# A change to a kernel

A Trainium2 kernel in raw Bass. Each change is traced through the code before it is run; then its result is given, and at the end why.

## The inputs

From the reference program:

~~~python
kernel_name = 'mk_adj_ffn_d2_adj_r2_1663c5'
~~~

The reference program's inputs, by name, type and shape:

~~~text
x: float32 [128, 64, 128]
adj: int32 [64, 64]
L0_gnn_w_qkv: float32 [128, 384]
L0_gnn_ln1_g: float32 [128]
L0_gnn_ln1_b: float32 [128]
L0_gnn_ln2_g: float32 [128]
L0_gnn_ln2_b: float32 [128]
L0_gnn_w1: float32 [128, 128]
L0_gnn_b1: float32 [128]
L0_gnn_w2: float32 [128, 128]
L0_gnn_b2: float32 [128]
L0_ffn_ln1_w: float32 [128]
L0_ffn_ln2_w: float32 [128]
L0_ffn_wq: float32 [128, 128]
L0_ffn_wk: float32 [64, 128]
L0_ffn_wv: float32 [64, 128]
L0_ffn_wo: float32 [128, 128]
L0_ffn_router_w: float32 [8, 128]
L0_ffn_w1: float32 [8, 341, 128]
L0_ffn_w2: float32 [8, 128, 341]
L0_ffn_w3: float32 [8, 341, 128]
L1_gnn_W1: float32 [128, 128]
L1_gnn_W2: float32 [128, 128]
L1_gnn_W3: float32 [128, 128]
L1_ffn_Wg: float32 [128, 8]
L1_ffn_bg: float32 [8]
L1_ffn_W1: float32 [8, 128, 512]
L1_ffn_b1: float32 [8, 512]
L1_ffn_W2: float32 [8, 512, 128]
L1_ffn_b2: float32 [8, 128]
~~~

## The kernel

This version passes the check below. Parts that the changes do not touch are left out, as marked.

~~~python
from collections import namedtuple
from contextlib import ExitStack
import concourse.bass as bass
from concourse import mybir
F32 = mybir.dt.float32
BF16 = mybir.dt.bfloat16
I32 = mybir.dt.int32
ALU = mybir.AluOpType
ACT = mybir.ActivationFunctionType
AX = mybir.AxisListType
FRAMES, NODES, C = 128, 64, 128
PAIRS = FRAMES // 2
PG = 4
GROUPS = PAIRS // PG
GT = PG * 128
PB = 2 * PG
EPS_LN = 1e-5
EPS_RMS = 1e-6
H0, D0 = 8, 16
H1, KV1, D1 = 4, 2, 32
NE = 8
HID1 = 341
HID2 = 512
TILE = 256
CAP = PAIRS * 128 + TILE
HALF = TILE // 2
FULL = 2 * PAIRS * 128 // TILE - 1
# ... lines 28 to 33 stand in the diff
SPARE = (2 * SPARE_FULL + TILES - FULL + 1) // 2
TRASH = (NE + SPARE) * TILE
CH1 = [(0, 128), (128, 128), (256, 85)]
CH2 = [(128 * i, 128) for i in range(4)]
TAKEN = []
class Signal:
    def __init__(self, sem, per):
        self.sem, self.per = sem, per
    def now(self, g, j=0):
        return self.sem, (g + 3) * self.per + (j + 1)
    def before(self, g, j=None, turns=1):
        return self.sem, (g + 3 - turns) * self.per + (self.per if j is None else j + 1)
def take_semaphore(ctx, nc, name):
    sem = ctx.enter_context(nc.semaphore(name))
    TAKEN.append(sem)
    return sem
# ... lines 50 to 61 left out
def open_signals(eng, signals):
    for s in signals:
        eng.sem_inc(s.sem, 3 * s.per)
def turns(eng, first, last, body):
    with eng.Fori(first, last) as g:
# ... lines 67 to 69 left out
def skewed(eng, step, first=2, ahead=2):
# ... lines 71 to 73 left out
    with eng.Fori(first // 2, end) as turn:
# ... lines 75 to 84 left out
def runs_batch(t):
    return not isinstance(t, int) or 0 <= t < GROUPS // 2
# ... lines 87 to 89 left out
def build(nc, A, out):
    TAKEN.clear()
    with ExitStack() as ctx:
        def sb(name, shape, dt=F32):
            return ctx.enter_context(nc.sbuf_tensor(name, shape, dt))
        x = sb("x", [128, PAIRS, C])
        ident = sb("ident", [128, 128])
# ... lines 97 to 105 left out
        nobody = sb("nobody", [128, TRASH // 128, ROW])
# ... lines 107 to 123 left out
        list1, list2 = [nc.dram_tensor(f"dispatch{i}", ((NE + 1) * CAP, ROW), F32, kind="Internal").ap() for i in (1, 2)]
# ... lines 125 to 151 left out
        c = dict(ident=ident, identb=identb, half=half, rev=rev, tri=tri, ones=ones, adj=adj, ids=ids, nobody=nobody,
# ... lines 153 to 155 left out
        T = Tables(ctx, nc)
        ahead = Ahead(ctx, nc, "ahead", max(A[n].shape[-1] for n in ("c_wall1", "c_wall2")))
        with ExitStack() as attention_ctx:
            sizes = dict(s=1024, pt=1024, v0=1088, v1=1088, y=GT, yT=GT, sq=GT, fT=GT)
            common = {n: attention_ctx.enter_context(nc.sbuf_tensor("common_" + n, [128, size], F32)) for n, size in sizes.items()}
# ... lines 161 to 169 left out
def norm_stats(dve, src, st, mv, ve, bn, agg, vs, g, eps, gate, waits=()):
# ... lines 171 to 177 left out
    for p in range(PG):
        dve.bn_aggr(mv[:, p, :], st[:, p, :]).then_inc(agg.sem, 1)
    dve.wait_ge(*agg.now(g, PG - 1))
    dve.tensor_scalar(ve[:, :], mv[:, :, 1], eps, None, ALU.add).then_inc(vs.sem, 1)
def phase_gnn0(nc, A, x, c, banks, behind, early, attention, common):
    ident, identb, half, maskb, adj, nobody = (c[n] for n in "ident identb half maskb adj nobody".split())
    with ExitStack() as ctx:
        def sb(name, shape, dt=F32):
            return ctx.enter_context(nc.sbuf_tensor("g0_" + name, shape, dt))
        def sig(name, per=1):
            return Signal(take_semaphore(ctx, nc, "g0_" + name), per)
# ... lines 189 to 196 left out
        mv0, mv1, mv2 = [sb(f"mv{i}", [128, PG, 2]) for i in range(3)]
        ve0, ve1, ve2 = [sb(f"ve{i}", [128, PG]) for i in range(3)]
        rs0 = [sb(f"rs0{i}", [128, PG]) for i in range(2)]
        rs1, rs2 = [sb(f"rs{i}", [128, PG]) for i in (1, 2)]
# ... lines 201 to 215 left out
        masks = take_semaphore(ctx, nc, "g0_masks")
        q_zero = take_semaphore(ctx, nc, "g0_q_zero")
        v_zero = take_semaphore(ctx, nc, "g0_v_zero")
# ... lines 219 to 246 left out
        bT, bQ0, bQ1, bF, bS0, bS1, bPT, bO = banks
        x_dram = early["x_dram"]
        with nc.Block() as block:
# ... lines 250 to 265 left out
            def _(act):
                act.dma_start(ident[:, :], A["c_ident"]).then_inc(early["first"], 16)
# ... lines 268 to 280 left out
        with nc.Block() as block:
# ... lines 282 to 291 left out
            def _(pe):
                xTv = xT[:, :].rearrange("c (p f n) -> c p f n", p=PG, f=2)
                def head_T(i):
# ... lines 295 to 300 left out
                    for p in range(PG):
                        ins = pe.transpose(bT[:, 128 * p:128 * p + 128], xn[i % 4][:, p, :], ident[:, :])
# ... lines 303 to 346 left out
                def probs_T(i, p):
# ... lines 348 to 351 left out
                    for hp in range(4):
                        ins = pe.transpose(bPT[:, 128 * hp:128 * hp + 128],
                                           s[:, p % 2, 2 * hp:2 * hp + 2, :].rearrange("p h m -> p (h m)"), ident[:, :])
                    ins.then_inc(pe_pt.sem, 1)
                def mix(i, p, b):
                    if not runs(i):
                        return
                    pe.wait_ge(*pt_ready.now(i, p))
                    pe.wait_ge(*v_ready.now(i, 1))
                    pe.wait_ge(*o_ready.now(i, p - 1))
                    w = 2 * (D0 + 1)
                    for hp in range(4):
                        for f in range(2):
                            ins = pe.matmul(bO[64 * f:64 * f + 64, w * hp:w * hp + w],
                                            pt[:, p % 2, hp, 64 * f:64 * f + 64],
                                            vs[b][:, 2 * p + f, hp, :, :].rearrange("m h d -> m (h d)"),
                                            start=(hp == 0), stop=True, skip_group_check=True)
                    ins.then_inc(pe_o.sem, 1)
                def ffn_T(i):
# ... lines 371 to 377 left out
                    for p in range(PG):
                        ins = pe.transpose(bT[:, 128 * p:128 * p + 128], y1[:, p, :], ident[:, :])
# ... lines 380 to 396 left out
                def step(g, b):
# ... lines 398 to 402 left out
                    mix(g, 0, b)
# ... lines 404 to 406 left out
                    mix(g, 1, b)
# ... lines 408 to 410 left out
                    mix(g, 2, b)
# ... lines 412 to 414 left out
                    mix(g, 3, b)
# ... lines 416 to 430 left out
            def _(act):
                def head_xT(i):
# ... lines 433 to 436 left out
                    act.activation(xT[:, :], bT[:, :], ACT.Copy).then_inc(xT_ready.sem, 1)
                def head_xn(i):
                    if not runs(i):
                        return
                    act.wait_ge(*off_ready.now(i))
                    if i > 3:
                        act.wait_ge(*t_ready.now(i - 4))
                    for p in range(PG):
                        act.activation(xn[i % 4][:, p, :], xp(i, p), ACT.Identity, bias=off[i % 2][:, p:p + 1],
                                       scale=rs0[i % 2][:, p:p + 1]).then_inc(xn_ready.sem, 1)
# ... lines 447 to 491 left out
                def ffn_T(i):
# ... lines 493 to 496 left out
                    act.activation(y1T[:, :], bT[:, :], ACT.Copy).then_inc(y1T_ready.sem, 1)
# ... lines 498 to 505 left out
                def step(g, b):
# ... lines 507 to 520 left out
                    head_xn(g + 2)
# ... lines 522 to 538 left out
            def _(dve):
# ... lines 540 to 565 left out
                def norm(i, p, b):
                    if not runs(i):
                        return
                    bv = bO[:, 0:H0 * (D0 + 1)].rearrange("n (h d) -> n h d", h=H0)
                    dve.wait_ge(*pe_o.now(i, p))
                    dve.wait_ge(*o_ready.now(i, p - 2))
                    dve.reciprocal(rc[:, p % 2, :], bv[:, :, D0]).then_inc(rc_ready.sem, 1)
                    dve.wait_ge(*rc_ready.now(i, p))
                    if p == 0:
                        dve.wait_ge(*y1m.before(i, turns=2))
                    m = rc[:, p % 2, :]
                    dve.tensor_tensor(ts[b][:, p, :].rearrange("n (h d) -> n h d", h=H0), bv[:, :, 0:D0],
                                      bass.AP(m.tensor, m.offset, [m.ap[0], [1, H0], [0, D0]]), ALU.mult)\
                       .then_inc(o_ready.sem, 1)
# ... lines 580 to 617 left out
                def step(g, b):
                    if g == -1:
                        dve.wait_ge(early["first"], 16 * 4)
                        dve.tensor_copy(identb[:, :], ident[:, :]).then_inc(masks, 1)
# ... lines 622 to 626 left out
                    norm(g - 1, 3, 1 - b)
# ... lines 628 to 630 left out
                    norm(g, 0, b)
# ... lines 632 to 634 left out
                    norm(g, 1, b)
# ... lines 636 to 638 left out
                    norm(g, 2, b)
# ... lines 640 to 642 left out
                def tail(part):
                    b = (GROUPS - 1) % 2
                    if part == 0:
                        norm(GROUPS - 1, PG - 1, b)
# ... lines 647 to 766 left out
class Routing:
    def __init__(self, ctx, nc, name, consts, state):
        def sb(n, shape, dt=F32):
            return ctx.enter_context(nc.sbuf_tensor(f"{name}_{n}", shape, dt))
        def sig(n, per=1):
            return Signal(take_semaphore(ctx, nc, f"{name}_{n}"), per)
        self.c, self.state = consts, state
        self.lg = sb("lg", [128, PB, NE])
        self.eq = sb("eq", [128, PB, NE])
        self.m = sb("m", [128, 2, PB])
        self.key = sb("key", [128, 2, PB])
        self.oh = sb("oh", [128, 2, PB, NE])
        self.both = sb("both", [128, PB, NE], BF16)
        self.d = sb("d", [128, PAIRS, NE + 1])
        self.z = sb("z", [128, PAIRS])
        self.rows = sb("rows", [128, PB + 1, NE])
        self.pick = sb("pick", [128, 2, PB, NE])
        self.posf = sb("posf", [128, 2, PB])
        self.pos = [sb(f"pos{i}", [128, 2, PB], I32) for i in range(2)]
        self.step = sig("step", 12)
        self.both_ready = sig("both_ready")
        self.d_ready = sig("d_ready", 2)
        self.e_ready = sig("e_ready")
        self.wstep = sig("wstep", 5)
        self.pstep = sig("pstep", 5)
# ... lines 792 to 798 stand in the diff
        self.tagged = sig("tagged", 2)
        self.pool_signals = [self.tagged]
    def tensor_logits(self, pe, bank, flatT, wr, half):
        lo = NE * PG * half
        for p in range(PG):
            i = pe.matmul(bank[:, lo + NE * p:lo + NE * p + NE], flatT[:, 128 * p:128 * p + 128], wr[:, :],
                          start=(p == 0 and half == 0), stop=True, skip_group_check=True)
        i.then_inc(self.pe_logits.sem, 1)
    def tensor_rank(self, pe, t, bank):
        pe.wait_ge(*self.both_ready.now(t))
        pe.wait_ge(*self.step.now(t, 0))
        r = bank[:, 64:64 + NE * (PB + 1)]
        pe.matmul(r[:, 0:NE * PB], self.c["tri"][:, :], self.both[:, :, :].rearrange("t p e -> t (p e)"),
                  start=True, stop=False, skip_group_check=True)
        for q in range(PB):
            m = self.both[:, q, :]
            i = pe.matmul(r[:, NE * (q + 1):NE * (PB + 1)], self.c["ones"][:, :],
                          bass.AP(m.tensor, m.offset, [m.ap[0], [0, PB - q], [1, NE]]),
                          start=False, stop=(q == PB - 1), skip_group_check=True)
        i.then_inc(self.pe_rank.sem, 1)
    def vector_choose(self, dve, t, bank, with_z):
        c = self.c
        def over_e(ap):
            return bass.AP(ap.tensor, ap.offset, [ap.ap[0], [1, PB], [0, NE]])
        rev = bass.AP(c["rev"], 0, [c["rev"][:, :].ap[0], [0, PB], [1, NE]])
        s = self.step
        dve.wait_ge(*self.pe_logits.now(2 * t + 1))
        bv = bank[:, 0:NE * PB].rearrange("t (p e) -> t p e", p=PB)
        if self.state.get("bias") is not None:
            b = self.state["bias"]
            dve.tensor_tensor(self.lg[:, :, :], bv, bass.AP(b, 0, [b[:, :].ap[0], [0, PB], [1, NE]]), ALU.add)\
# ... lines 830 to 862 left out
        d = self.d[:, bass.ds(t * PB, PB), :]
# ... lines 864 to 893 left out
    def vector_rows(self, dve, t, bank):
        base = self.state["base"]
        s = self.pstep
        dve.wait_ge(*self.pe_rank.now(t))
        dve.wait_ge(*s.before(t))
        b = base[:, :]
        dve.tensor_tensor(self.rows[:, :, :], bank[:, 64:64 + NE * (PB + 1)].rearrange("t (p e) -> t p e", e=NE),
                          bass.AP(b.tensor, b.offset, [b.ap[0], [0, PB + 1], [1, NE]]), ALU.add).then_inc(s.sem, 1)
        dve.wait_ge(*s.now(t, 0))
        dve.tensor_copy(base[:, :], self.rows[:, PB, :]).then_inc(s.sem, 1)
        r = self.rows[:, 0:PB, :]
        dve.tensor_tensor(self.pick[:, :, :, :].rearrange("t k p e -> t k (p e)"),
                          self.oh[:, :, :, :].rearrange("t k p e -> t k (p e)"),
                          bass.AP(r.tensor, r.offset, [r.ap[0], [0, 2], [1, PB * NE]]), ALU.mult).then_inc(s.sem, 1)
        dve.wait_ge(*s.now(t, 2))
        dve.tensor_reduce(self.posf[:, :, :], self.pick[:, :, :, :], AX.X, ALU.add).then_inc(s.sem, 1)
        dve.wait_ge(*s.now(t, 3))
        self.wait_landed(dve, t - 2)
# ... lines 912 to 918 stand in the diff
        pool.sem_inc(self.gate.sem, 1)
        pool.tensor_copy(flat[:, :, C], self.c["ids"][:, bass.ds(t * PB, PB)]).then_inc(self.tagged.sem, 1)
        pool.tensor_copy(flat[:, :, C + 1], self.key[:, 0, :]).then_inc(self.tagged.sem, 1)
    def pool_scatter(self, pool, t, first, last, flat, dest):
        pool.wait_ge(*self.pstep.now(t, 4))
        pool.wait_ge(*self.tagged.now(t, 1))
# ... lines 925 to 932 stand in the diff
class Tables:
    links = 28
    def __init__(self, ctx, nc):
        def sb(n, shape, dt=F32):
            return ctx.enter_context(nc.sbuf_tensor("tab_" + n, shape, dt))
        self.tail = sb("tail", [128, NE], I32)
        self.cneg = sb("cneg", [128, NE])
        self.ti, self.tj = sb("ti", [128, NE], I32), sb("tj", [128, NE], I32)
        self.tf, self.th = sb("tf", [128, NE]), sb("th", [128, NE])
        self.first, self.own = sb("first", [128, NE + 1]), sb("own", [128, NE + 1])
        self.step = sb("step", [128, 2, NE])
        self.left, self.cumleft = sb("left", [128, NE]), sb("cumleft", [128, NE])
        self.cm, self.cum = sb("cm", [128, NE, NE]), sb("cum", [128, NE])
        self.ge, self.go = sb("ge", [128, TILES, NE]), sb("go", [128, TILES, NE])
# ... lines 947 to 949 left out
    def signals(self, ctx, nc, name):
        self.chain, self.filled = [take_semaphore(ctx, nc, f"{name}_{n}") for n in ("chain", "filled")]
    def vector(self, dve, c, base, counted):
# ... lines 953 to 957 left out
        HPE = CAP // HALF
# ... lines 959 to 1008 left out
class Ahead:
    def __init__(self, ctx, nc, name, width):
        self.w = ctx.enter_context(nc.sbuf_tensor(f"{name}_w", [128, width], F32))
        self.xg = ctx.enter_context(nc.sbuf_tensor(f"{name}_xg", [128, 2, ROW], F32))
        self.probe = ctx.enter_context(nc.sbuf_tensor(f"{name}_probe", [128, 1], F32))
        self.loaded = {n: ctx.enter_context(nc.semaphore(f"{name}_{n}_loaded")) for n in ("m1", "m2")}
    def sync(self, sp, name, T, R, wall, rows_in):
        sp.wait_ge(T.chain, T.links)
        at = sp.value_load(T.table[0:1, 0, 0:1], min_val=0, max_val=(NE + 1) * (CAP // HALF) - 2)
# ... lines 1018 to 1021 left out
        sp.dma_start(self.xg[:, :, :], rows_in.rearrange("(a p) c -> a p c", p=HALF)[bass.ds(at, 2), :, :].rearrange("a p c -> p a c"))\
# ... lines 1023 to 1025 left out
def attention_parts(ctx, nc, W, x, vn, psum, banks, c, T, state, dest, early, later, common, ahead, wall):
    ident, identb, half = c["ident"], c["identb"], c["half"]
    def sb(name, shape, dt=F32):
        return ctx.enter_context(nc.sbuf_tensor("a1_" + name, shape, dt))
    def sig(name, per=1):
        return Signal(take_semaphore(ctx, nc, "a1_" + name), per)
# ... lines 1032 to 1036 left out
    st, mv = sb("st", [128, PG, 6]), sb("mv", [128, PG, 2])
# ... lines 1038 to 1055 left out
    flat = [common[n][:, 0:PB * ROW].rearrange("n (p c) -> n p c", p=PB) for n in ("v0", "v1")]
    fT = common["fT"]
    gate, act_gate = sig("gate"), sig("act_gate")
    setup = take_semaphore(ctx, nc, "a1_setup")
    R = Routing(ctx, nc, "a1r", c, state)
# ... lines 1061 to 1081 left out
    bT, bP0, bP1, bR, bS0, bS1, bO0, bO1 = banks
# ... lines 1083 to 1085 left out
    made = take_semaphore(ctx, nc, "a1_made")
# ... lines 1087 to 1115 left out
    def xt(i, p):
        return x[:, bass.ds(i * PG + p, 1), :].rearrange("p a c -> p (a c)")
# ... lines 1118 to 1121 left out
    def tensor(pe, free_S, tail):
        def head_T(i):
# ... lines 1124 to 1132 left out
            for p in range(PG):
                ins = pe.transpose(bT[:, 128 * p:128 * p + 128], h[:, p, :], ident[:, :])
# ... lines 1135 to 1147 left out
        def turned_T(i):
# ... lines 1149 to 1152 left out
            for n in range(2):
                for p in range(PG):
                    ins = pe.transpose(P_BANKS[n][:, 128 * p:128 * p + 128], r[:, p, n, :], ident[:, :])
# ... lines 1156 to 1175 left out
        def probs_T(i, u):
# ... lines 1177 to 1179 left out
            for n in range(4):
                ins = pe.transpose(S_BANKS[u][:, 128 * n:128 * n + 128],
                                   s[:, u, n, :, :].rearrange("n k m -> n (k m)"), ident[:, :])
            ins.then_inc(pe_pt.sem, 1)
        def mix(i, b):
            if not runs(i):
                return
            pe.wait_ge(*x2_ready.before(i))
            pe.wait_ge(*y_ready.before(i))
            w = KV1 * (D1 + 1)
            for u in range(2):
                pe.wait_ge(*pt_ready.now(i, u))
                for n in range(4):
                    fr = 4 * u + n
                    ins = pe.matmul(O_BANKS[fr % 2][:, w * (fr // 2):w * (fr // 2) + w], pt[:, fr, :],
                                    vs[b][:, fr, :, :].rearrange("m k d -> m (k d)"),
                                    start=(fr < 2), stop=True, skip_group_check=True)
            ins.then_inc(pe_o.sem, 1)
        def out_T(i):
# ... lines 1199 to 1205 left out
            for p in range(PG):
                ins = pe.transpose(bT[:, 128 * p:128 * p + 128], y[:, p, :, :, :].rearrange("n r k d -> n (r k d)"),
                                   ident[:, :])
# ... lines 1209 to 1217 left out
        def flat_T(i, b):
            if not runs(i):
                return
            if runs(i + 1):
                pe.wait_ge(*yT_ready.now(i + 1))
            pe.wait_ge(*flat_ready.now(i, PG - 1))
            for p in range(PG):
                ins = pe.transpose(bT[:, 128 * p:128 * p + 128], flat[b // 2][:, PG * (b % 2) + p, 0:C], ident[:, :])
            ins.then_inc(pe_fT.sem, 1)
        def logits(i, t, b):
# ... lines 1228 to 1232 left out
            R.tensor_logits(pe, bR, fT, wr, b % 2)
        def step(g, b, h):
# ... lines 1235 to 1239 left out
            if b % 2 == 0 and runs_batch(h - 2):
                R.tensor_rank(pe, h - 2, bR)
# ... lines 1242 to 1245 left out
            flat_T(g - 2, (b - 2) % 4)
# ... lines 1247 to 1252 left out
            mix(g, b % 2)
        return step
    def scalar(act, tail):
        def head_T(i):
# ... lines 1257 to 1263 left out
            act.activation(hT[:, :], bT[:, :], ACT.Copy).then_inc(hT_ready.sem, 1)
# ... lines 1265 to 1302 left out
        def out_T(i):
# ... lines 1304 to 1307 left out
            act.activation(yT[:, :], bT[:, :], ACT.Copy).then_inc(yT_ready.sem, 1)
# ... lines 1309 to 1325 left out
        def out_flat(i, t, b):
# ... lines 1327 to 1331 left out
            for p in range(PG):
                act.activation(flat[b // 2][:, PG * (b % 2) + p, 0:C], vt(i, p), ACT.Copy, scale=root[:, 2, p:p + 1]).then_inc(flat_ready.sem, 1)
        def flat_T(i):
            if not runs(i):
                return
            act.wait_ge(*pe_fT.now(i))
            act.wait_ge(*R.pe_logits.before(i))
            act.activation(fT[:, :], bT[:, :], ACT.Copy, scale=ln2w[:, 0:1]).then_inc(fT_ready.sem, 1)
        def step(g, b, h):
# ... lines 1341 to 1349 left out
            flat_T(g - 2)
# ... lines 1351 to 1359 left out
    def vector(dve, x_ready, tail):
        def head_stats(i):
            if not runs(i):
                return
            norm_stats(dve, lambda p: xt(i, p), st, mv, pin[:, 0, :], bn, part, vs_ready, i, EPS_LN, gate,
# ... lines 1365 to 1369 left out
        def head_vn(i):
# ... lines 1371 to 1373 left out
            for p in range(PG):
                dve.tensor_scalar(vt(i, p), xt(i, p), mv[:, p, 0:1], root[:, 0, p:p + 1],
# ... lines 1376 to 1417 left out
        def norm(i):
            if not runs(i):
                return
            ov = both_o[:, :, 0:2 * H1 * (D1 + 1)].rearrange("n f (h d) -> n f h d", d=D1 + 1)
            dve.wait_ge(*pe_o.now(i))
            dve.wait_ge(*y_ready.before(i))
            dve.reciprocal(rc[:, :, :], ov[:, :, :, D1]).then_inc(rc_ready.sem, 1)
            dve.wait_ge(*rc_ready.now(i))
            dve.wait_ge(*pe_yT.before(i))
            for f in range(2):
                for n in range(REP):
                    rows = slice(64 * n, 64 * n + 64)
                    m = rc[rows, f, :]
                    dve.tensor_tensor(y[64 * f:64 * f + 64, :, n, :, :],
                                      ov[rows, f, :, 0:D1].rearrange("n (p k) d -> n p k d", k=KV1),
                                      bass.AP(m.tensor, m.offset, [m.ap[0], [KV1, PG], [1, KV1], [0, D1]]), ALU.mult)\
                       .then_inc(y_ready.sem, 1)
# ... lines 1435 to 1447 left out
        def step(g, b, h):
# ... lines 1449 to 1456 left out
            if b % 2 == 0 and runs_batch(h - 2):
                R.vector_rows(dve, h - 2, bR)
# ... lines 1459 to 1464 left out
            if b % 2 == 1 and runs_batch(h - 1):
                R.vector_choose(dve, h - 1, bR, True)
# ... lines 1467 to 1469 left out
            norm(g)
            if g == 0:
                tail(4)
            out_ms(g - 1)
        return step
    def gpsimd(pool):
        def roots(g):
            if not runs_root(g):
                return
            lo, hi = (0 if runs(g + 2) else 2), (3 if runs(g - 2) else 2)
            if runs(g + 2):
                pool.wait_ge(*in_ready.now(g + 2))
                pool.wait_ge(*vn_ready.before(g + 2))
                pool.wait_ge(*h_ready.before(g + 2))
            if runs(g - 2):
                pool.wait_ge(*ms_ready.now(g - 2))
                pool.wait_ge(*flat_ready.before(g - 2))
# ... lines 1487 to 1499 stand in the diff
        act.activation(ahead.probe[:, :], ident[:, 0:1], ACT.Silu)
    def vector_end(dve):
        T.vector(dve, c, state["base"], R.pstep.now(GROUPS // 2 - 1, 4))
        R.vector_weights(dve, True)
    def gpsimd_end(pool):
        R.pool_tail(pool)
    def sync(sp):
        T.sync(sp, c, dest)
        ahead.sync(sp, "m1", T, R, wall, dest)
    return Parts(prepare_pool, prepare_dve, open_pool, open_dve, open_act, open_pe, tensor, scalar, scalar_end, vector,
                 vector_end, gpsimd, gpsimd_end, sync, hT_ready)
def phase_experts(nc, banks, c, T, state, rows_in, rows_out, wall, swiglu, name, x, late, scale, ahead):
    chunks = CH1 if swiglu else CH2
    HID = HID1 if swiglu else HID2
# ... lines 1514 to 1516 left out
    ident = c["ident"]
    with ExitStack() as ctx:
        def sb(n, shape, dt=F32):
            return ctx.enter_context(nc.sbuf_tensor(f"{name}_{n}", shape, dt))
        def sig(n, per=UN):
            return Signal(take_semaphore(ctx, nc, f"{name}_{n}"), per)
        def raw(n):
            return take_semaphore(ctx, nc, f"{name}_{n}")
        w = [ahead.w] + [sb(f"w{i}", [128, NW]) for i in range(1, UN)]
        xg = [ahead.xg] + [sb(f"xg{i}", [128, 2, ROW]) for i in range(1, UN)]
# ... lines 1527 to 1542 left out
        HPE = CAP // HALF
        bT, bY = banks[0], banks[7]
# ... lines 1545 to 1553 left out
        def sent(g, j):
            if not isinstance(g, int):
                return g * 32
            return sum(16 * halves(i, j) for i in range(g) if j < tiles_in(i))
        def here(eng, g, j):
            if j == 0 and isinstance(g, int) and g == 0:
                eng.wait_ge(ahead.loaded[name], 32)
            else:
                eng.wait_ge(loaded[j], g * 32 if j == 0 else (g + 1) * 32)
        with nc.Block() as block:
            @block.sync
            def _(sp):
                def read(g, j):
                    if j == 0 and isinstance(g, int) and g == 0:
                        return
                    at = sp.value_load(table[0:1, 0, bass.ds(g * UN + j, 1)], min_val=0, max_val=(NE + 1) * HPE - 2)
# ... lines 1570 to 1574 left out
                    sp.dma_start(xg[j][:, 0:n, :], list_halves[bass.ds(at, n), :, :].rearrange("a p c -> p a c")).then_inc(loaded[j], 16)
# ... lines 1576 to 1583 left out
            def _(pool):
                def body(g):
                    for j in range(tiles_in(g)):
# ... lines 1587 to 1589 left out
                        for t in range(halves(g, j)):
                            pool.indirect_dma_start(
                                out=rows_out, out_offset=bass.IndirectOffsetOnAxis(ap=dsti[j][:, t:t + 1], axis=0),
                                in_=yb[j][:, t, :], in_offset=None).then_inc(stored[j], 16)
# ... lines 1594 to 1596 left out
                for j in range(UN):
                    pool.wait_ge(stored[j], sent(TURNS, j))
            @block.tensor
            def _(pe):
                open_signals(pe, [pe_x, pe_up, pe_down])
                def x_T(g, j):
# ... lines 1603 to 1606 left out
                    for t in range(halves(g, j)):
                        i = pe.transpose(bT[:, 128 * t:128 * t + 128], xg[jj][:, t, 0:C], ident[:, :])
# ... lines 1609 to 1635 left out
                def body(g, first=False, last=False):
                    n = tiles_in(g)
                    for j in range(n):
                        up(g, j)
                        if not (last and j == n - 1):
# ... lines 1641 to 1646 left out
                for g in range(LIKE, TURNS):
                    body(g, last=g == TURNS - 1)
                down(TURNS - 1, LAST - 1)
            @block.scalar
            def _(act):
                open_signals(act, [xT_ready, act_done])
                def x_T(g, j):
# ... lines 1654 to 1656 left out
                    if scale is None:
                        act.activation(xT[j % 2][:, 0:rows], bT[:, 0:rows], ACT.Copy).then_inc(xT_ready.sem, 1)
                    else:
                        act.activation(xT[j % 2][:, 0:rows], bT[:, 0:rows], ACT.Copy, scale=scale[:, 0:1]).then_inc(xT_ready.sem, 1)
                def body(g, last=False):
                    n = tiles_in(g)
                    for j in range(n):
# ... lines 1664 to 1677 left out
                        if not (last and j == n - 1):
# ... lines 1679 to 1681 left out
                for g in range(LIKE, TURNS):
                    body(g, last=g == TURNS - 1)
            @block.vector
            def _(dve):
# ... lines 1686 to 1697 left out
                def late_add(g, j):
                    xt = x[:, bass.ds(g * UN + j, 1), :]
                    dve.tensor_tensor(xt, xt, late[:, bass.ds(g * UN + j, 1), :], ALU.add)
# ... lines 1701 to 1715 left out
                def where(g, j):
                    here(dve, g, j)
                    if not isinstance(g, int) or g > 0:
                        dve.wait_ge(stored[j], sent(g, j))
# ... lines 1720 to 1726 left out
                def stored_before(g, j):
                    gg = g - 1 if j < 0 else g
                    if not isinstance(gg, int) or gg > 0:
                        dve.wait_ge(stored[j % UN], sent(gg, j % UN))
# ... lines 1731 to 1738 left out
class Combine:
    def __init__(self, ctx, nc, name, state, rows, depth=2):
# ... lines 1741 to 1743 left out
        self.landed = [take_semaphore(ctx, nc, f"{name}_landed{i}") for i in range(depth)]
        self.mixed = Signal(take_semaphore(ctx, nc, f"{name}_mixed"), 2 * PG)
        self.gate = take_semaphore(ctx, nc, f"{name}_gate")
        self.dve_signals = [self.mixed]
    def fetch(self, eng, turn):
        for b in range(self.depth):
            g = turn * self.depth + b
            if not isinstance(turn, int) or turn > 0:
                eng.wait_ge(*self.mixed.before(g, turns=self.depth))
            eng.sem_inc(self.gate, 1)
            for k in range(2):
                eng.dma_start(self.ys[b][:, k, :, :], self.rows[:, k, bass.ds(g * PG, PG), :]).then_inc(self.landed[b], 16)
    def vector_mix(self, dve, g, b, x):
        w = self.state["w"]
        dve.wait_ge(self.landed[b], (g - b) * (32 // self.depth) + 32)
        for k in range(2):
            if k:
                dve.wait_ge(*self.mixed.now(g, PG - 1))
            for p in range(PG):
                xt = x[:, bass.ds(g * PG + p, 1), :].rearrange("p a c -> p (a c)")
                dve.scalar_tensor_tensor(out=xt, in0=self.ys[b][:, k, p, :], scalar=w[:, k, bass.ds(g * PG + p, 1)], in1=xt,
                                         op0=ALU.mult, op1=ALU.add).then_inc(self.mixed.sem, 1)
def phase_gnn1(nc, W, x, banks, c, T, state1, rows1, state2, dest, ahead, wall):
    ident, identb, half, adj = c["ident"], c["identb"], c["half"], c["adj"]
    with ExitStack() as ctx:
        def sb(name, shape, dt=F32):
            return ctx.enter_context(nc.sbuf_tensor("g1_" + name, shape, dt))
        def sig(name, per=1):
            return Signal(take_semaphore(ctx, nc, "g1_" + name), per)
        w1, w2, w3, wg, bg = (W[n] for n in "w1 w2 w3 wg bg".split())
        mask = sb("mask", [128, NODES], BF16)
        st, mv = sb("st", [128, 2, PG, 6]), sb("mv", [128, 2, PG, 2])
        ve, rs = sb("ve", [128, 2, PG]), sb("rs", [128, 2, PG])
        xn = sb("xn", [128, PG, C])
        xT = sb("xT", [128, GT])
        h1, h2 = sb("h1", [128, GT]), sb("h2", [128, GT])
        h3 = sb("h3", [128, PG, C + 1])
        e0 = sb("e0", [128, PG, NODES])
        e1 = sb("e1", [128, PG, NODES])
        mx = sb("mx", [128, PG])
        s = sb("s", [128, PG, NODES])
        pr = sb("pr", [128, PG, 2, NODES])
# ... lines 1786 to 1792 stand in the diff
        T.signals(ctx, nc, "g1t")
        M = Combine(ctx, nc, "g1c", state1, rows1)
        bn, part, vs = [sig("bn0", PG), sig("bn1", PG)], [sig("part0", PG), sig("part1", PG)], [sig("vs0"), sig("vs1")]
        xn_ready, h3_ready = sig("xn_ready", PG), sig("h3_ready")
        e_steps = sig("e_steps", 3)
        rc_ready, o_ready, x3_ready = sig("rc_ready", 2), sig("o_ready", PG), sig("x3_ready")
        flat_ready = sig("flat_ready", PG)
        gate = sig("gate")
        dve_signals = bn + part + vs + [xn_ready, e_steps, rc_ready, x3_ready, flat_ready]\
            + R.dve_signals + M.dve_signals
        xT_ready, h12_ready, p_ready, pt_ready, fT_ready = sig("xT_ready"), sig("h12_ready", 2), sig("p_ready", 2), sig("pt_ready"), sig("fT_ready")
        own_ready = sig("own_ready", 2)
        act_signals = [xT_ready, h12_ready, h3_ready, own_ready, p_ready, pt_ready, o_ready, fT_ready] + R.act_signals
# ... lines 1806 to 1809 left out
        bT, bH1, bH2, bH3, bE, bO0, bO1, bR = banks
# ... lines 1811 to 1830 left out
        def xt(i, p):
            return x[:, bass.ds(i * PG + p, 1), :].rearrange("p a c -> p (a c)")
        with nc.Block() as block:
            @block.tensor
            def _(pe):
                def head_T(i):
# ... lines 1837 to 1840 left out
                    for p in range(PG):
                        ins = pe.transpose(bT[:, 128 * p:128 * p + 128], xn[:, p, :], ident[:, :])
# ... lines 1843 to 1866 left out
                def probs_T(i):
                    if not runs(i):
                        return
                    pe.wait_ge(*o_ready.before(i))
                    pe.wait_ge(*p_ready.now(i, 1))
                    for p in range(PG):
                        ins = pe.transpose(bE[:, 128 * p:128 * p + 128], pr[:, p, :, :].rearrange("n f m -> n (f m)"), ident[:, :])
                    ins.then_inc(pe_pt.sem, 1)
                def mix(i):
                    if not runs(i):
                        return
                    pe.wait_ge(*o_ready.before(i))
                    pe.wait_ge(*pt_ready.now(i))
                    pe.wait_ge(*h3_ready.now(i))
                    for u, bank in enumerate([bO0, bO1]):
                        for n in range(2):
                            p = 2 * u + n
# ... lines 1884 to 1897 stand in the diff
                        return
                    pe.wait_ge(*fT_ready.now(i))
                    if b % 2 == 0:
                        pe.wait_ge(*R.pstep.before(t, 0))
                    R.tensor_logits(pe, bR, fT, wg, b % 2)
                def step(g, b, h):
# ... lines 1904 to 1914 stand in the diff
            def _(act):
                def head(i):
                    if not runs(i):
                        return
                    act.wait_ge(*pe_xT.now(i))
                    act.wait_ge(*pe_h.before(i))
                    act.activation(xT[:, :], bT[:, :], ACT.Copy).then_inc(xT_ready.sem, 1)
                    for n, (bank, h) in enumerate([(bH1, h1), (bH2, h2)]):
                        act.wait_ge(*pe_h.now(i, n))
                        act.wait_ge(*pe_e.before(i))
                        act.activation(h[:, :], bank[:, :], ACT.Copy).then_inc(h12_ready.sem, 1)
                def head_h3(i):
                    if not runs(i):
                        return
# ... lines 1929 to 1963 left out
                def flat_T(i):
                    if not runs(i):
                        return
                    act.wait_ge(*pe_fT.now(i))
                    act.wait_ge(*R.pe_logits.before(i))
                    act.activation(fT[:, :], bT[:, :], ACT.Copy).then_inc(fT_ready.sem, 1)
                def step(g, b, h):
# ... lines 1971 to 1974 left out
                    flat_T(g - 1)
# ... lines 1976 to 1979 left out
                act.activation(ahead.probe[:, :], ident[:, 0:1], ACT.Gelu)
            @block.vector
            def _(dve):
                def head_x(i, b):
                    if runs(i):
                        M.vector_mix(dve, i, b, x)
                def head_stats(i):
                    if not runs(i):
                        return
                    norm_stats(dve, lambda p: xt(i, p), st[:, 0, :, :], mv[:, 0, :, :], ve[:, 0, :], bn[0], part[0],
                               vs[0], i, EPS_LN, gate, [M.mixed.now(i, 2 * PG - 1), root_ready.before(i)])
                def head_xn(i):
                    if not runs(i):
                        return
                    dve.wait_ge(*root_ready.now(i))
                    dve.wait_ge(*pe_xT.before(i))
                    for p in range(PG):
                        dve.tensor_scalar(xn[:, p, :], xt(i, p), mv[:, 0, p, 0:1], rs[:, 0, p:p + 1],
                                          ALU.subtract, ALU.mult).then_inc(xn_ready.sem, 1)
# ... lines 1999 to 2012 left out
                def norm(i):
                    if not runs(i):
                        return
                    for u, bank in enumerate([bO0, bO1]):
                        dve.wait_ge(*pe_o.now(i, u))
                        ov = bank[:, 0:2 * (C + 1)].rearrange("n (p c) -> n p c", p=2)
                        dve.wait_ge(*o_ready.before(i))
                        dve.reciprocal(rc[:, 2 * u:2 * u + 2], ov[:, :, C]).then_inc(rc_ready.sem, 1)
                def residual(i):
                    if not runs(i):
                        return
                    dve.wait_ge(*o_ready.now(i, PG - 1))
                    xg = x[:, bass.ds(i * PG, PG), :]
                    dve.tensor_tensor(xg, xg, o[:, :, :], ALU.add).then_inc(x3_ready.sem, 1)
                def flat_stats(i):
                    if not runs(i):
# ... lines 2029 to 2053 stand in the diff
                T.vector(dve, c, state2["base"], R.pstep.now(GROUPS // 2 - 1, 4))
                R.vector_weights(dve, False)
            @block.gpsimd
            def _(pool):
                def roots(g):
                    lo, hi = (0 if runs(g + 2) else 1), (2 if runs(g - 1) else 1)
                    if lo >= hi:
                        return
                    if runs(g + 2):
                        pool.wait_ge(*vs[0].now(g + 2))
                        pool.wait_ge(*xn_ready.before(g + 2))
                    if runs(g - 1):
                        pool.wait_ge(*vs[1].now(g - 1))
                        pool.wait_ge(*flat_ready.before(g - 1))
                    pool.tensor_tensor(rs[:, lo:hi, :], ve[:, lo:hi, :], half[:, 0:PB].rearrange("t (k p) -> t k p", k=2)[:, lo:hi, :],
                                       ALU.pow).then_inc(root_ready.sem, 1)
# ... lines 2070 to 2081 stand in the diff
            def _(sp):
                turns(sp, 0, GROUPS // 2, lambda turn: M.fetch(sp, turn))
                T.sync(sp, c, dest)
                ahead.sync(sp, "m2", T, R, wall, dest)
        clear_taken(nc)
def phase_finish(nc, x, state, rows, out_dram):
    with ExitStack() as ctx:
        M = Combine(ctx, nc, "fin", state, rows, depth=DEPTH)
        stored = take_semaphore(ctx, nc, "fin_stored")
        with nc.Block() as block:
            @block.vector
            def _(dve):
                open_signals(dve, M.dve_signals)
        with nc.Block() as block:
# ... lines 2096 to 2166 left out
~~~

## The check

Each version is built for the chip and then run in the instruction-level simulator with its race detector on. The run must end, and the outputs must be finite and agree with the reference within bounds. A version can fail by a data race, a semaphore race, a deadlock, NaN or inf, wrong values, a read of memory that it has not written, or a refusal by the build. The simulator fills memory that was never written with NaN and refuses most reads of bytes that still belong to an earlier tile. The race detector takes semaphore waits and drains, with what follows from them, as order. Queue order serves between TensorE's matmuls and transposes, except in the row-tile case below; on another engine it does not order a compute instruction's write after an earlier compute instruction's read, whatever the distance. It also counts as data races, when nothing orders them, two engines on one PSUM bank and 32-partition quadrant, reads included; two matmuls from different row tiles of one tiling mode into one bank and quadrant; and two Pool instructions in which different Q7 cores both read or both write the same 16 partitions, the cores being counted from each operand's start partition. A wait on an engine's compute instruction covers its earlier compute instructions. Most reads of SBUF or PSUM bytes last written under another tensor's name are refused, padding included.

## Change 1, to the kernel above

~~~diff
--- before.py
+++ after.py
@@ -28,6 +28,7 @@
 TILES = FULL + (2 * PAIRS * 128 + NE * (HALF - 1)) // HALF - 2 * FULL
 UN = 4
 DEPTH = 8
+OUT = 3
 TOKENS = FRAMES * NODES
 ROW = C + 2
 SPARE_FULL = NE // 2 - 1
@@ -792,7 +793,7 @@
         self.pe_logits = sig("pe_logits")
         self.pe_rank = sig("pe_rank")
         self.gate = sig("gate")
-        self.landed = [take_semaphore(ctx, nc, f"{name}_landed{i}") for i in range(2)]
+        self.landed = [take_semaphore(ctx, nc, f"{name}_landed{i}") for i in range(OUT)]
         self.dve_signals = [self.step, self.both_ready, self.d_ready, self.wstep, self.pstep]
         self.act_signals = [self.e_ready]
         self.pe_signals = [self.pe_logits, self.pe_rank]
@@ -912,7 +913,10 @@
         dve.tensor_copy(self.pos[t % 2][:, :, :], self.posf[:, :, :]).then_inc(s.sem, 1)
     def wait_landed(self, eng, t):
         if t >= 0:
-            eng.wait_ge(self.landed[t % 2], (t // 2 + 1) * (16 * 2 * PB))
+            for i in range(OUT):
+                eng.wait_ge(self.landed[i], self.sent(2 * PB * t + 2 * PB - 1, i))
+    def sent(self, last, i):
+        return 16 * ((last - i) // OUT + 1)
     def pool_tag(self, pool, t, flat):
         pool.wait_ge(*self.tagged.before(t, turns=2))
         pool.wait_ge(*self.step.now(t, 4))
@@ -925,8 +929,11 @@
         pool.sem_inc(self.gate.sem, 1)
         for n in range(first, last):
             p, k = n // 2, n % 2
+            at = 2 * PB * t + n
+            if at >= OUT:
+                pool.wait_ge(self.landed[at % OUT], self.sent(at - OUT, at % OUT))
             pool.indirect_dma_start(out=dest, out_offset=bass.IndirectOffsetOnAxis(ap=self.pos[t % 2][:, k, p:p + 1], axis=0),
-                                    in_=flat[:, p, :], in_offset=None).then_inc(self.landed[t % 2], 16)
+                                    in_=flat[:, p, :], in_offset=None).then_inc(self.landed[at % OUT], 16)
     def pool_tail(self, pool):
         for t in range(GROUPS // 2 - 2, GROUPS // 2):
             self.wait_landed(pool, t)
@@ -1487,13 +1494,11 @@
             pool.tensor_tensor(root[:, lo:hi, :], pin[:, lo:hi, :], cube[:, lo:hi, :], ALU.pow).then_inc(root_ready.sem, 1)
         def step(g, b, h):
             roots(g)
-            if b % 2 == 0 and runs_batch(h - 3):
-                R.pool_scatter(pool, h - 3, 14, 16, flat[(h - 3) % 2], dest)
             if b % 2 == 0 and runs_batch(h - 2):
                 R.pool_tag(pool, h - 2, flat[h % 2])
                 R.pool_scatter(pool, h - 2, 0, 6, flat[h % 2], dest)
             if b % 2 == 1 and runs_batch(h - 2):
-                R.pool_scatter(pool, h - 2, 6, 14, flat[h % 2], dest)
+                R.pool_scatter(pool, h - 2, 6, 16, flat[h % 2], dest)
         return step
     def scalar_end(act):
         R.scalar_exp(act, True)
@@ -1786,7 +1791,7 @@
         pt = sb("pt", [128, PG, 128])
         rc = sb("rc", [128, PG])
         o = sb("o", [128, PG, C])
-        flat = [sb(f"flat{i}", [128, PB, ROW]) for i in range(2)]
+        flat = [sb(f"flat{i}", [128, PB, ROW]) for i in range(3)]
         fT = sb("fT", [128, GT])
         setup = take_semaphore(ctx, nc, "g1_setup")
         R = Routing(ctx, nc, "g1r", c, dict(state2, bias=bg))
@@ -1884,14 +1889,14 @@
                             ins = pe.matmul(bank[:, (C + 1) * n:(C + 1) * n + C + 1], pt[:, p, :], h3[:, p, :],
                                             start=(n == 0), stop=True, skip_group_check=True)
                         ins.then_inc(pe_o.sem, 1)
-                def flat_T(i, b):
+                def flat_T(i):
                     if not runs(i):
                         return
                     if runs(i + 2):
                         pe.wait_ge(*xT_ready.now(i + 2))
                     pe.wait_ge(*flat_ready.now(i, PG - 1))
                     for p in range(PG):
-                        ins = pe.transpose(bT[:, 128 * p:128 * p + 128], flat[b // 2][:, PG * (b % 2) + p, 0:C], ident[:, :])
+                        ins = pe.transpose(bT[:, 128 * p:128 * p + 128], flat[i // 2 % 3][:, PG * (i % 2) + p, 0:C], ident[:, :])
                     ins.then_inc(pe_fT.sem, 1)
                 def logits(i, t, b):
                     if not runs(i):
@@ -1904,11 +1909,14 @@
                     scores(g)
                     head_T(g + 1)
                     head_h(g + 1)
-                    if b % 2 == 1 and runs_batch(h - 1):
-                        R.tensor_rank(pe, h - 1, bR)
                     probs_T(g)
-                    flat_T(g - 1, (b - 1) % 4)
-                    mix(g)
+                    if b % 2 == 1:
+                        mix(g)
+                        if runs_batch(h - 1):
+                            R.tensor_rank(pe, h - 1, bR)
+                    flat_T(g - 1)
+                    if b % 2 == 0:
+                        mix(g)
                     logits(g - 1, h if b % 2 else h - 1, (b - 1) % 4)
                 in_pairs(step)
             @block.scalar
@@ -2029,25 +2037,31 @@
                         return
                     norm_stats(dve, lambda p: xt(i, p), st[:, 1, :, :], mv[:, 1, :, :], ve[:, 1, :], bn[1], part[1],
                                vs[1], i, EPS_LN, gate, [x3_ready.now(i)] + ([root_ready.now(i + 2)] if i > 0 else []))
-                def flat_norm(i, t, b):
+                def flat_norm(i, t):
                     if not runs(i):
                         return
                     dve.wait_ge(*root_ready.now(i + 3))
-                    R.wait_landed(dve, t - 2)
+                    R.wait_landed(dve, t - 3)
                     for p in range(PG):
-                        dve.tensor_scalar(flat[b // 2][:, PG * (b % 2) + p, 0:C], xt(i, p), mv[:, 1, p, 0:1], rs[:, 1, p:p + 1],
+                        dve.tensor_scalar(flat[t % 3][:, PG * (i % 2) + p, 0:C], xt(i, p), mv[:, 1, p, 0:1], rs[:, 1, p:p + 1],
                                           ALU.subtract, ALU.mult).then_inc(flat_ready.sem, 1)
                 def step(g, b, h):
                     flat_stats(g - 1)
-                    if b % 2 == 1 and runs_batch(h - 1):
-                        R.vector_choose(dve, h - 1, bR, False)
                     soft(g)
-                    if b % 2 == 1 and runs_batch(h - 1):
-                        R.vector_rows(dve, h - 1, bR)
-                    head_x(g + 3, 1 - b % 2)
-                    flat_norm(g - 1, h if b % 2 else h - 1, (b - 1) % 4)
-                    head_xn(g + 2)
-                    norm(g)
+                    if b % 2 == 1:
+                        if runs_batch(h - 1):
+                            R.vector_choose(dve, h - 1, bR, False)
+                        flat_norm(g - 1, h)
+                        norm(g)
+                        if runs_batch(h - 1):
+                            R.vector_rows(dve, h - 1, bR)
+                        head_x(g + 3, 1 - b % 2)
+                        head_xn(g + 2)
+                    else:
+                        head_x(g + 3, 1 - b % 2)
+                        flat_norm(g - 1, h - 1)
+                        head_xn(g + 2)
+                        norm(g)
                     head_stats(g + 3)
                     residual(g)
                 in_pairs(step)
@@ -2070,12 +2084,12 @@
                 def step(g, b, h):
                     roots(g)
                     if b % 2 == 1 and runs_batch(h - 2):
-                        R.pool_scatter(pool, h - 2, 14, 16, flat[h % 2], dest)
+                        R.pool_scatter(pool, h - 2, 14, 16, flat[(h - 2) % 3], dest)
                     if b % 2 == 1 and runs_batch(h - 1):
-                        R.pool_tag(pool, h - 1, flat[(h - 1) % 2])
-                        R.pool_scatter(pool, h - 1, 0, 6, flat[(h - 1) % 2], dest)
+                        R.pool_tag(pool, h - 1, flat[(h - 1) % 3])
+                        R.pool_scatter(pool, h - 1, 0, 6, flat[(h - 1) % 3], dest)
                     if b % 2 == 0 and runs_batch(h - 2):
-                        R.pool_scatter(pool, h - 2, 6, 14, flat[h % 2], dest)
+                        R.pool_scatter(pool, h - 2, 6, 14, flat[(h - 2) % 3], dest)
                 in_pairs(step)
                 R.pool_tail(pool)
             @block.sync
~~~

### Trace

1. Hunks in order.
- `OUT = 3` is a new constant.
- `self.landed` grows from 2 to `OUT` semaphores per `Routing`.
- `wait_landed` now waits on three semaphores with counts from the new `sent`.
- `pool_scatter` numbers its DMAs `at = 2 * PB * t + n`, waits before each with `at >= OUT`, and increments `landed[at % OUT]`.
- The attention pool step moves rows 14 to 16 into the odd step of the same batch.
- gnn1 `flat` has three buffers instead of two.
- gnn1 `flat_T` indexes `flat[i // 2 % 3]` and loses `b`.
- The gnn1 PE step puts `mix` and the rank before `flat_T` on odd steps.
- The gnn1 DVE step reorders odd steps, and `flat_norm` waits for `t - 3`.
- The gnn1 pool step uses `% 3` buffers.

2. Constants. PAIRS = 64, GROUPS = 16, so there are 8 batches. PB = 8 gives 16 DMAs per batch and `at` runs 0 to 127. `t` indexes the list `self.pos[t % 2]`, so it is a Python int, and `at >= OUT` and `i // 2 % 3` are ordinary arithmetic.

3. Are the counts exact? Before DMA `at`, its semaphore has had `at // 3` DMAs.
- at = 3: `sent(0, 0)` = 16.
- at = 50: `sent(47, 2)` = 16·16 = 256, and 2, 5, ..., 47 are 16 DMAs.
- at = 127: `sent(124, 1)` = 16·42 = 672, and 1, ..., 124 are 42 DMAs.

Each count is the full total of the earlier DMAs on that semaphore.

4. Can one wait be met by different increments? The DMA page of the Trainium skill warns that two DMAs in flight on one semaphore can fill each other's count. Here the pool waits for the whole earlier total before issuing the next DMA on it, so one semaphore has one DMA in flight. `wait_landed(0)` asks for `sent(15, i)`, which is 96, 80, 80: six, five and five DMAs, 16 together. For t = 7, `sent(127, i)` is 688, 688, 672, or 128 DMAs. The line `pool.wait_ge(self.landed[at % OUT], ...)` settles it.

5. Issue order must follow `at`. Attention issues 0 to 6 on the even step and 6 to 16 on the odd one, before the next batch. gnn1 issues 0 to 6 (odd), 6 to 14 (even), then 14 to 16 ahead of `pool_tag(h - 1)` on the next odd step. Both ascend, and the new pool waits depend only on DMAs already issued.

6. Does the attention move leave a wait unfed? `pool_scatter` needs `pstep.now(t, 4)`, which wrote the whole of `pos`, and `tagged.now(t, 1)`; both were met at the 0 to 6 call. Rows 14 and 15 now land earlier than before. The waits in `out_flat` are not shown; earlier landings can only help them. `vector_rows` of batch t waits for t − 2, whose last DMA was issued three steps earlier. `pool_tail` covers all 128.

7. gnn1 buffer agreement. On an odd step g = 2h+1, `flat_norm(g - 1, h)` writes `flat[h % 3]`, and `flat_T` reads `(2h)//2 % 3` = h % 3. On an even step g = 2h, `flat_norm(g - 1, h - 1)` writes (h−1) % 3 and `(2h-1)//2` = h−1 agrees. The half `i % 2` equals the old `b % 2`. Tag and scatter use (h−1) % 3 and (h−2) % 3 with the same batch number.

8. Reuse of `flat[t % 3]`. DVE writes after `R.wait_landed(dve, t - 3)`, so every DMA read of batch t−3 is complete. The PE transposes of t−3 precede its logits, then choose, rank, rows and scatter, so landing covers them too. The pool tag of t writes columns C and C+1 after `step.now(t, 4)`, from `vector_choose(t)`, which DVE issues after `flat_norm` of both halves of t; the landed wait therefore precedes it. Third-buffer bytes: 0:C by DVE, C and C+1 by the pool, all before the scatter.

9. Odd step, DVE against PE, g = 2h+1. DVE: `soft(g)`, choose(h−1), `flat_norm(2h)`, `norm(g)`, rows(h−1), `head_x`, `head_xn`. PE: `probs_T(g)`, `mix(g)`, rank(h−1), `flat_T(2h)`, logits(2h).
- choose needs logits 2h−1, issued on PE in step 2h.
- `flat_norm` needs `root_ready.now(2h+3)`, which the pool gives in `roots(g)` from `vs[1].now(g - 1)` (this step's `flat_stats`) and the previous step's `head_stats` and `head_xn`.
- `norm` needs `mix`; rows needs rank; rank needs choose.
- logits(2h) waits for `pstep.before(h, 0)`, which is rows(h−1) op 0, after rank.

There is no cycle between these two.

10. ACT in that circle: could `mix(g)` wait on something behind ACT's `flat_T(g - 1)`? `mix` waits for `o_ready.before(g)`, `pt_ready.now(g)` and `h3_ready.now(g)`. The output of g−1 must precede ACT `flat_T(g - 1)`, since `flat_norm(g - 1)` needs its residual. Whether the ACT copy of `pt` for g stands before or after `flat_T(g - 1)` is in lines left out (1971 to 1979). If after, odd steps would deadlock, as PE now issues `flat_T` behind `mix`; the printed lines do not show this, so it stays an open risk, not a finding.

11. Pool cycle: rows(h−1) waits for landed h−3. The pool issued 14 to 16 of h−3 in step g−2, before tag(h−2), with no need for rows(h−1). Similarly `flat_norm(2h, h)` waits for landed h−3. Neither blocks.

12. PSUM bank bR. Rank waits for `step.now(t, 0)`, after DVE reads the logits. logits(2h) overwrite only after rows op 0 has read the rank. The bank bT keeps its order: `head_T(g+1)`, ACT copy, then `flat_T` after `xT_ready.now(i + 2)`. Moving `mix` to bO0 and bO1 earlier keeps its own `o_ready.before` wait.

13. Write after read on DVE. `head_stats(g+3)` overwrites `mv[:, 0]` after `head_xn(g+2)`; that pair stays in this order. The wait inside `norm_stats` between its statistics and `bn_aggr` is left out. `flat_stats(g)` overwrites `mv[:, 1]`, read by `flat_norm(g - 1)`; it waits for `x3_ready.now(g)`, a later DVE instruction, which covers the read. `rc` is guarded by `o_ready.before(i)`.

14. Ends. At g = 17, h = 8: `mix(17)` returns, then rank(7), choose(7) and rows(7) run. At g = 18 and 19 the scatters 6 to 14 and 14 to 16 of batch 7 run, as before. `Ahead.sync` has a left-out stretch that takes `R`; no printed line uses the old counts.

15. Space grows by 8·130·4 = 4160 bytes per partition in gnn1; the total cannot be formed from the printed lines. One more semaphore per routing object is small against the 256 on the core, of which some are reserved, that the Trainium skill's overview page gives.

16. Weighing. No printed line yields a fault. The riskiest new access is the DVE write of `flat[t % 3]`, closed by `R.wait_landed(dve, t - 3)`. The residual doubt is a deadlock through the unseen ACT order in step 10. The forecast is a pass.

Verdict before the run: it passes the check (chance of passing: 73 in 100).

### Result

The version passed the check. It also gave the right result on a Trainium2 chip.

## Why change 1 passed

A near version failed with a semaphore race:

~~~text
SemaphoreRace: Pool (I-9279) waits for semaphore $124 a1r_landed0 >= 16, which can be met by Pool (I-9270) (incremented it to 16) and also by Pool (I-9276) (incremented it to 48): on hardware the wait may pass after either.
~~~

From that version to this one:

~~~diff
--- before.py
+++ after.py
@@ -794,5 +794,5 @@
         self.pe_rank = sig("pe_rank")
         self.gate = sig("gate")
-        self.landed = [take_semaphore(ctx, nc, f"{name}_landed{i}") for i in range(2)]
+        self.landed = [take_semaphore(ctx, nc, f"{name}_landed{i}") for i in range(OUT)]
         self.dve_signals = [self.step, self.both_ready, self.d_ready, self.wstep, self.pstep]
         self.act_signals = [self.e_ready]
@@ -914,5 +914,8 @@
     def wait_landed(self, eng, t):
         if t >= 0:
-            eng.wait_ge(self.landed[t % 2], (t // 2 + 1) * (16 * 2 * PB))
+            for i in range(OUT):
+                eng.wait_ge(self.landed[i], self.sent(2 * PB * t + 2 * PB - 1, i))
+    def sent(self, last, i):
+        return 16 * ((last - i) // OUT + 1)
     def pool_tag(self, pool, t, flat):
         pool.wait_ge(*self.tagged.before(t, turns=2))
@@ -927,10 +930,9 @@
         for n in range(first, last):
             p, k = n // 2, n % 2
-            back = 2 * PB * t + n - OUT
-            if back >= 0:
-                b = back // (2 * PB)
-                pool.wait_ge(self.landed[b % 2], (b // 2 * 2 * PB + back % (2 * PB) + 1) * 16)
+            at = 2 * PB * t + n
+            if at >= OUT:
+                pool.wait_ge(self.landed[at % OUT], self.sent(at - OUT, at % OUT))
             pool.indirect_dma_start(out=dest, out_offset=bass.IndirectOffsetOnAxis(ap=self.pos[t % 2][:, k, p:p + 1], axis=0),
-                                    in_=flat[:, p, :], in_offset=None).then_inc(self.landed[t % 2], 16)
+                                    in_=flat[:, p, :], in_offset=None).then_inc(self.landed[at % OUT], 16)
     def pool_tail(self, pool):
         for t in range(GROUPS // 2 - 2, GROUPS // 2):
~~~

The place most likely to break is the new throttle in `pool_scatter`, which waits on a semaphore while other scatters are in flight. `self.landed[at % OUT]` with `self.sent(at - OUT, at % OUT)` keeps it right. Before DMA `at` is issued, the pool waits for the whole total of the earlier DMAs on that semaphore, so each of the three has one DMA in flight and only one increment can complete a wait.

The near version used `self.landed[t % 2]`, so DMAs 0, 1 and 2 were all in flight on `a1r_landed0`. Before DMA 3 it waited for 16, meaning DMA 0. The message says that I-9270 (to 16) or I-9276 (to 48) could meet that wait; these are likely DMAs 0 and 2. The message states the checker's rule, and the Trainium skill's DMA page gives the chip's: engines of a later DMA can fill the count of an earlier one, so one semaphore belongs to each in-flight slot.

The kernel before the change shared a semaphore within a batch too. It was protected there because `wait_landed` asked only for the batch's full total, and `self.wait_landed(dve, t - 2)` held back the batch that would next use that semaphore.

The trace in hindsight. Step 4 decided it, with the counts of step 3: 16, 256 and 672 before DMAs 3, 50 and 127, and batch totals 96, 80, 80 and 688, 688, 672, which recount to 16 and 128 DMAs. Step 16 named the write of `flat[t % 3]` as the riskiest access; the near run points to the semaphores, which step 4 had closed. Step 10 left a deadlock open on unprinted ACT lines, and the result settles that there is none. The `norm_stats` wait in step 13 and the waits of `out_flat` in step 6 also lay in left-out lines; the pass shows no race there in the simulator. The space sum in step 15 could not be formed, and the build accepted it.

To carry over. When a change throttles DMAs by waiting for one several places back, check that each increment of the semaphore that the wait does not count is ordered after the wait or after the increments that it counts, and recount each wait as the full total of the DMAs on it up to the last one that it must cover.
